# A change to a kernel

A Trainium2 kernel in raw Bass. Each change is traced through the code before it is run; then its result is given, and at the end why.

## The inputs

The reference program's inputs, by name, type and shape:

~~~text
L0_attn_h: float32 [4, 1024, 128]
L0_attn_ln_w: float32 [2, 128]
L0_attn_ln_b: float32 [2, 128]
L0_attn_Wk: float32 [2, 128, 128]
L0_attn_Wv: float32 [2, 128, 128]
L0_attn_Wr: float32 [2, 128, 128]
L0_attn_Wo: float32 [2, 128, 128]
L0_ffn_router_w: float32 [128, 8]
L0_ffn_router_b: float32 [8]
L0_ffn_w_c_fc: float32 [8, 128, 512]
L0_ffn_b_c_fc: float32 [8, 1, 512]
L0_ffn_w_gate: float32 [8, 128, 512]
L0_ffn_b_gate: float32 [8, 1, 512]
L0_ffn_w_c_proj: float32 [8, 512, 128]
L0_ffn_b_c_proj: float32 [8, 1, 128]
~~~

## The kernel

This version passes the check below. Parts that the changes do not touch are left out, as marked.

~~~python
from contextlib import ExitStack
import numpy as np
import concourse.bass as bass
from concourse import mybir
ALU = mybir.AluOpType
ACT = mybir.ActivationFunctionType
AX = mybir.AxisListType
F32 = mybir.dt.float32
F32R = mybir.dt.float32r
BF16 = mybir.dt.bfloat16
U32 = mybir.dt.uint32
P = 128
B, T, L = 4, 1024, 2
TILES = T // P
HT = TILES // 2
HALF = HT * P
QUARTERS = 4
QT = TILES // QUARTERS
E, K, H = 8, 2, 512
HC = H // P
CAP = int(1.2 * K * T // E)
COLS = CAP + CAP % 2
PART = 104
# ... lines 24 to 29 left out
LAST = B - 1
LAST_PART, LAST_ROW = divmod(CAP - 1, PART)
EPS = 1e-5
DECAY = 0.95
assert CAP <= COLS <= SLOTS and L == 2 and K == 2
# ... lines 35 to 76 stand in the diff
TENSOR_ROUTE = {2: [("turn", 4)], 3: [("turn", 5)], 4: [("logits", 0)], 5: [("logits", 1)], 8: [("count", 0)]}
SCALAR_MIX = {9: [("turned", 0)], 10: [("kr", 0)], 12: [("turned", 1)], 13: [("kr", 1)], 19: [("turned", 2)],
              20: [("kr", 2)], 21: [("turned", 3)], 23: [("kr", 3)]}
SCALAR_ROUTE = {2: [("turned", 4)], 4: [("turned", 5)], 6: [("lead", 0)]}
VECTOR_MIX = {6: [("norm", 0)], 9: [("norm", 1)], 11: [("mix", 0)], 14: [("mix", 1)], 15: [("add", 0), ("stats", 2)],
# ... lines 82 to 129 left out
def step(b, n):
    return nth(b, 4, n + 1) if n < 4 else nth(b, 2, n - 3)
# ... lines 132 to 137 left out
def later(b):
    return b > 0
def time_mix_moe(nc, h, ln_w, ln_b, Wk, Wv, Wr, Wo, router_w, router_b, w_fc, b_fc, w_gate, b_gate,
                 w_proj, b_proj, out):
    with ExitStack() as ctx:
        def sb(name, shape, dt=F32):
            return ctx.enter_context(nc.sbuf_tensor(name, shape, dt))
        def sem(name):
            return ctx.enter_context(nc.semaphore(name))
        ident = sb("ident", [P, P])
# ... lines 148 to 157 left out
        rbias_sb = sb("rbias_sb", [P, E])
        fc_hi = sb("fc_hi", [P, E, H], F32R)
        fc_lo = sb("fc_lo", [P, E, H], F32R)
# ... lines 161 to 167 stand in the diff
        x_in = sb("x_in", [P, 2, TILES, P])
        x_mid = sb("x_mid", [P, 2, TILES, P])
        normed = sb("normed", [P, TILES, P])
        stats = sb("stats", [P, 2, 3, TILES, 6])
        moments = sb("moments", [P, 2, 3, TILES, 2])
        shifted = sb("shifted", [P, 2, 3, TILES])
        rstd = sb("rstd", [P, 2, 3, TILES])
# ... lines 175 to 204 left out
        w_in = x_ln[:, 2:4, :, :]
# ... lines 206 to 215 left out
        tokens = w_mix[0:PART, :, :].rearrange("p w d -> p (w d)")
# ... lines 217 to 223 left out
        scale = [held[:, :].rearrange("p (j d) -> p j d", d=P) for held in (mixed, kv_sb)]
# ... lines 225 to 228 left out
        pair = [[ctx.enter_context(nc.psum_tensor(f"pair{i}{n}", [P, 512], F32)) for n in "gh"] for i in range(2)]
        ps_o = ctx.enter_context(nc.psum_tensor("ps_o", [P, 512], F32))
        bank = [ctx.enter_context(nc.psum_tensor(f"bank{i}", [P, 512], F32)) for i in range(3)]
        def sums(q):
            return (bank[2], bank[0], bank[1], pair[0][0])[q]
        def mix_banks(b, n):
# ... lines 235 to 248 stand in the diff
        expert_rows = [nc.dram_tensor(f"expert_rows{i}", [E * SLOTS, P], F32, kind="Internal").ap()
                       for i in range(2)]
        returned = nc.dram_tensor("returned", [K * T, P], F32, kind="Internal").ap()
        consts_made = sem("consts_made")
# ... lines 253 to 257 left out
        proj_in = sem("proj_in")
# ... lines 259 to 266 left out
        normed_made = [sem("normed_made"), sem("normed_made_last")]
        turned_ps = [sem("turned_ps"), sem("turned_ps_last")]
        turned_sb = [sem("turned_sb"), sem("turned_sb_last")]
# ... lines 270 to 274 left out
        kv_made = sem("kv_made")
        state_made = sem("state_made")
        mixed_made = sem("mixed_made")
        out_made = sem("out_made")
        x_added = sem("x_added")
        skip_made = sem("skip_made")
# ... lines 281 to 290 left out
        rows_made = sem("rows_made")
# ... lines 292 to 298 left out
        slots_loaded = [sem(f"slots_loaded{g}") for g in range(GROUPS)]
        slots_turned = sem("slots_turned")
# ... lines 301 to 309 stand in the diff
        prod_made = sem("prod_made")
        hidden_made = sem("hidden_made")
# ... lines 312 to 314 left out
        gathered = [sem(f"gathered{q}") for q in range(QUARTERS)]
# ... lines 316 to 348 left out
        out_stored = [sem(f"out_stored{q}") for q in range(QUARTERS)]
# ... lines 350 to 362 left out
        def _(sp):
            def load_x(b):
                if b >= 2:
# ... lines 366 to 373 stand in the diff
                for g in groups:
                    if g == 0:
                        sp.wait_ge(scattered, nth(b, 16 * TILES * K, 16 * TILES * K))
                        if later(b):
                            sp.wait_ge(slots_turned, nth(b - 1, GROUPS, GROUPS))
                        else:
                            sp.wait_ge(rows_zeroed, 16 * GROUPS)
                    elif g >= SLOT_RING:
                        sp.wait_ge(slots_turned, nth(b, GROUPS, g - SLOT_RING + 1))
                    sp.dma_start(slot_in[:, g % SLOT_RING, :, :], slot_view[g]).then_inc(slots_loaded[g], 16)
            def load_homes():
                sp.wait_ge(scattered, nth(LAST, 16 * TILES * K, 16 * TILES * K))
                with nc.allow_non_contiguous_dma("one number of each row"):
                    sp.dma_start(home_f[:, :], home_view).then_inc(home_in, 16)
                    sp.dma_start(gap_last[:, :], gap_view).then_inc(gap_in, 16)
            def blank_returned():
                sp.wait_ge(blank_made, 1)
# ... lines 391 to 414 left out
            def store_out(b, q):
                if b < LAST:
                    sp.wait_ge(y_normed, nth(b, QUARTERS, q + 1))
                else:
                    sp.wait_ge(last_normed, q + 1)
                done = picked[:, QT * q:QT * q + QT, 0, :] if b < LAST else y_out[:, QT * q:QT * q + QT, :]
                sp.dma_start(out_view[b][:, QT * q:QT * q + QT, :], done).then_inc(out_stored[q], 16)
# ... lines 422 to 443 left out
            for i, w in ((2, Wr), (3, Wo)):
                sp.dma_start(w_raw[:, L * i:L * i + L, :], w.rearrange("l e d -> e l d")).then_inc(mix_weights_in, 16)
            load_expert(0)
            load_expert(1)
            load_x(1)
            sp.dma_start(router_sb[:, :], router_w).then_inc(router_in, 16)
            sp.dma_start(rbias_sb[:, :], router_b.partition_broadcast(P)).then_inc(router_in, 16)
            sp.wait_ge(zeroed, 3)
# ... lines 452 to 479 stand in the diff
        def _(pe):
            def fill(stage, b, n, ps):
                for _ in range(FILL.get((stage, b, n), 0)):
                    nc.tensor.matmul(ps[:, :].rearrange("p (j d) -> p j d", d=P), ones[:, :],
                                     ones[:, :].rearrange("p (o d) -> p o d", o=1).to_broadcast([P, 4, P]),
                                     start=True, stop=True)
            def turn(b, n):
                last = n // 4
                between = banks_between(b)
                if not last and step(b, n) > between:
                    pe.wait_ge(r_copied, step(b, n) - between)
# ... lines 491 to 505 stand in the diff
                pe.wait_ge(normed_made[last], step(b, n))
                for j in range(HT):
                    mm = nc.tensor.transpose(ps[:, P * j:P * j + P], source[:, HT * (n % 2) + j, :], ident[:, :])
                mm.then_inc(turned_ps[last], 1)
            def kvr(b, n):
# ... lines 511 to 513 left out
                between = banks_between(b)
                ps_r, ps_k, ps_v = mix_banks(b, n)
                if c > between:
                    pe.wait_ge(k_copied, c - between)
# ... lines 518 to 520 left out
                pe.wait_ge(turned_sb[0], c)
                if n == 0 and b >= 2:
                    pe.wait_ge(rows_made, b)
                if n == 2 and b >= 2:
                    pe.wait_ge(x_added, step(b, 0))
                    pe.wait_ge(slots_copied, nth(b - 2, GROUPS, 5))
                nc.tensor.matmul(ps_k[:, :], w_mix[:, layer, :], normT[:, half], start=True, stop=True)\
# ... lines 528 to 534 stand in the diff
                if n == 0 and b >= 2:
                    pe.wait_ge(logits_copied, nth(b - 1, 2, 2))
                nc.tensor.matmul(ps_v[:, :], w_mix[:, L + layer, :], normT[:, half], start=True, stop=True)\
                  .then_inc(v_made, 1)
# ... lines 539 to 558 stand in the diff
                c = step(b, n)
                pe.wait_ge(mixed_made, c)
                if b > 1 and n % 2 == 0:
                    pe.wait_ge(k_copied, c + 1)
                elif b > 1:
                    pe.wait_ge(kv_made, c)
                for j in range(HT):
                    mm = nc.tensor.matmul(out_bank(b, n)[:, P * j:P * j + P],
                                          mixed[:, HALF * (n % 2) + P * j:HALF * (n % 2) + P * j + P],
                                          w_mix[:, 3 * L + n // 2, :], start=(b > 1), stop=True,
                                          skip_group_check=(b < 2))
                mm.then_inc(out_made, 1)
# ... lines 571 to 582 stand in the diff
                    mm = nc.tensor.matmul(route_banks(b)[2][:, E * t:E * t + E], route_turned(b)[:, P * t:P * t + P],
                                          router_sb[:, :], start=True, stop=True)
                mm.then_inc(logits_made, 1)
            def count(b, _):
                if later(b):
                    pe.wait_ge(x_added, mixed_by(b) - 1)
                    pe.wait_ge(slots_copied, nth(b - 1, GROUPS, 2))
                else:
                    pe.wait_ge(logits_copied, nth(b, 2, 2))
                pe.wait_ge(chosen_made, nth(b, 1, 1))
                counts = route_banks(b)[1][:, 0:TILES * K * E].rearrange("p (j k e) -> p j k e", k=K, e=E)
                nc.tensor.matmul(route_banks(b)[1][:, 0:TILES * K * E], upto[:, :],
                                 chosen[:, :, :, :].rearrange("p j k e -> p (j k e)"),
                                 start=True, stop=False, skip_group_check=True)
# ... lines 597 to 606 left out
                if b == LAST:
                    for j in range(TILES):
                        mm = nc.tensor.matmul(route_banks(b)[1][:, TILES * K * E:TILES * K * E + E], ones[:, :],
# ... lines 610 to 634 stand in the diff
                    pe.wait_ge(r_copied, mixed)
                    pe.wait_ge(turned_sb[1], step(b, 5))
                if g == 1:
                    pe.wait_ge(k_copied, mixed)
                    pe.wait_ge(x_added, mixed - 1)
                    pe.wait_ge(rows_made, b + 1)
                if g == 2:
                    pe.wait_ge(kv_made, mixed)
                    pe.wait_ge(x_added, mixed)
# ... lines 644 to 648 left out
                if g == 3 and b + 1 < B:
                    pe.wait_ge(turned_sb[1], step(b + 1, 5))
                if g == 4 and b + 1 < B:
                    pe.wait_ge(rows_made, b + 2)
                if g == 4 and b + 2 < B:
                    pe.wait_ge(x_added, step(b + 2, 0))
                pe.wait_ge(slots_loaded[g], nth(b, 16, 16))
                for j in range(4):
                    mm = nc.tensor.transpose(bank[g % 3][:, P * j:P * j + P], slot_x[:, g % SLOT_RING, j, :],
                                             ident[:, :])
                mm.then_inc(slots_turned, 1)
            def hidden_pair(b, e, j):
                c = e * HC + j
                cols = slice(e * SLOTS, e * SLOTS + COLS)
# ... lines 663 to 675 stand in the diff
                for which, (hi, lo, made) in enumerate(((gate_hi, gate_lo, g_made), (fc_hi, fc_lo, h_made))):
                    ps = pair[c % 2][which][:, 0:COLS]
                    nc.tensor.matmul(ps, hi[:, e, chunk], slotT_hi[:, cols], start=True, stop=False)
                    nc.tensor.matmul(ps, hi[:, e, chunk], slotT_lo[:, cols], start=False, stop=False)
                    nc.tensor.matmul(ps, lo[:, e, chunk], slotT_hi[:, cols], start=False, stop=True).then_inc(made, 1)
            def project(b, e, pieces):
                for piece in pieces:
                    c, part = divmod(piece, PARTS)
                    if piece == 0:
# ... lines 685 to 687 left out
                        else:
                            pe.wait_ge(proj_in, 16 * E)
                            pe.wait_ge(x_added, step(1, 3))
# ... lines 691 to 717 left out
            def add_spread(part):
# ... lines 719 to 725 left out
                rows = PART + E if part == LAST_PART else PART
# ... lines 727 to 780 left out
        def _(act):
            def turned(b, n):
                half = n % 2
                last = n // 4
                act.wait_ge(turned_ps[last], step(b, n))
# ... lines 786 to 791 left out
                if last and not later(b):
                    act.wait_ge(weights_turned, 1)
                tokens = slice(HALF * half, HALF * half + HALF)
                if not last:
                    nc.scalar.activation(normT[:, tokens], mix_banks(b, n)[0][:, :], ACT.Identity,
                                         bias=lnb_sb[:, n // 2:n // 2 + 1],
                                         scale=lnw_sb[:, n // 2:n // 2 + 1]).then_inc(turned_sb[0], 1)
# ... lines 799 to 805 stand in the diff
                if c > 2:
                    act.wait_ge(mixed_made, c - 2)
                if c > 2 and n % 2 == 0:
# ... lines 809 to 819 stand in the diff
                  .then_inc(gap_turned, 1)
            def added(b, n):
                last = (n + 2) // 4
                act.wait_ge(stats_made[last], step(b, n + 2))
                act.wait_ge(out_made, step(b, n))
                dst = x_mid if n < 2 else x_in
# ... lines 826 to 842 stand in the diff
                if c == 0 and not later(b):
                    act.wait_ge(small_in, 16 * 2)
                if c >= 2 or later(b):
                    act.wait_ge(prod_made, nth(b, POINTS, c - 1))
                nc.scalar.activation(gate_s[:, c % 2, :], pair[c % 2][0][:, 0:COLS], ACT.Identity,
                                     bias=bgate_sb[:, e, j:j + 1]).then_inc(g_copied, 1)
            def silu(b, e, i):
                act.wait_ge(prod_made, nth(b, POINTS, e * HC + 2 * i + 2))
                if e >= 2 or later(b):
# ... lines 852 to 863 stand in the diff
                nc.scalar.activation(oversT[:, HALF * half:HALF * half + HALF], bank[1][0:E, :], ACT.Copy)\
                  .then_inc(over_copied, 1)
# ... lines 866 to 897 left out
            for i in range(2):
                nc.scalar.activation(w_mix[:, 4 * i:4 * i + 4, :],
# ... lines 900 to 907 stand in the diff
                period(b)
            silu(B - 1, E - 1, 1)
        @block.vector
        def _(dve):
            def source_of(b, n):
                return (x_in, x_mid, x_in)[n // 2][:, b % 2, :, :]
            def stats_of(b, n):
                norm, half = divmod(n, 2)
                r, last = b % 2, n // 4
# ... lines 917 to 921 left out
                elif norm > 0:
                    dve.wait_ge(x_added, step(b, n - 2))
                if b >= 2:
                    dve.wait_ge(normed_made[last], step(b - 2, n))
# ... lines 926 to 929 left out
                i.then_inc(stats_made[last], 1)
                dve.wait_ge(stats_made[last], step(b, n))
                for j in range(HT * half, HT * half + HT):
                    i = nc.vector.bn_aggr(moments[:, r, norm, j, :], stats[:, r, norm, j, :])
                i.then_inc(moments_made[last], 1)
            def norm_of(b, n):
                norm, half = divmod(n, 2)
                r, last = b % 2, n // 4
                dve.wait_ge(rstd_made[last], step(b, n))
# ... lines 939 to 945 stand in the diff
                if b < 2 and n > 1:
                    dve.wait_ge(x_added, step(b, n - 2))
                dst = x_ln[:, b % RING, :, :] if last else normed
                for j in range(HT * half, HT * half + HT):
                    i = nc.vector.tensor_scalar(dst[:, j, :], source_of(b, n)[:, j, :], moments[:, r, norm, j, 0:1],
                                                rstd[:, r, norm, j:j + 1], ALU.subtract, ALU.mult)
                i.then_inc(normed_made[last], 1)
            def skip_sum(b, _):
                dve.wait_ge(x_added, step(b, 1))
                dve.wait_ge(normed_made[0], step(b, 1))
                nc.vector.tensor_tensor(x_in[:, b % 2, :, :], x_in[:, b % 2, :, :], x_mid[:, b % 2, :, :], ALU.add)\
                  .then_inc(skip_made, 1)
            def kv_of(b, n):
                lo, hi = HALF * (n % 2), HALF * (n % 2) + HALF
# ... lines 960 to 964 left out
            def scan_of(b, n):
                lo, hi = HALF * (n % 2), HALF * (n % 2) + HALF
# ... lines 967 to 975 left out
                nc.vector.scalar_tensor_tensor(mixed[:, lo:hi], mixed[:, lo:hi], 1.0, kv_sb[:, lo:hi],
                                               ALU.add, ALU.mult).then_inc(mixed_made, 1)
# ... lines 978 to 980 left out
            def add(b, n):
                layer, half = divmod(n, 2)
                tiles = slice(HT * half, HT * half + HT)
                src = x_in[:, b % 2, tiles, :]
                dve.wait_ge(out_made, step(b, n))
                if layer == 0:
                    if b >= 2:
                        dve.wait_ge(out_made, step(b - 2, 3))
# ... lines 989 to 998 stand in the diff
                nc.vector.tensor_tensor(slotT_lo[:, cols], bank[g % 3][:, :], slotT_hi[:, cols].bitcast(F32),
                                        ALU.subtract).then_inc(slots_copied, 1)
            def top(b, half):
                tiles = range(HT * half, HT * half + HT)
                dve.wait_ge(router_in, 16 * 2)
                dve.wait_ge(logits_made, nth(b, 2, half + 1 if later(b) else 2))
                if later(b):
                    dve.wait_ge(top_index_made, nth(b - 1, 2, half + 1))
                nc.vector.tensor_tensor(logit[:, HT * half:HT * half + HT, :],
# ... lines 1008 to 1010 left out
                                        ALU.add).then_inc(logits_copied, 1)
# ... lines 1012 to 1023 left out
            def choice(b, _):
# ... lines 1025 to 1043 left out
            def rows(b, _):
# ... lines 1045 to 1070 left out
                if b == LAST:
                    nc.vector.tensor_copy(firsts[:, :], route_banks(b)[1][:, TILES * K * E:TILES * K * E + E])\
# ... lines 1073 to 1079 stand in the diff
                for j in range(QT * q, QT * q + QT):
                    i = nc.vector.scalar_tensor_tensor(picked[:, j, 0, :], picked[:, j, 0, :],
                                                       share[:, b % RING, j, 0:1],
                                                       x_ln[:, b % RING, j, :], ALU.mult, ALU.add)
                i.then_inc(part_made, 1)
            def second_sum(b, q):
                dve.wait_ge(part_made, nth(b, QUARTERS, q + 1))
# ... lines 1087 to 1091 left out
            def sum_stats(b, q):
                dve.wait_ge(y_made, nth(b, QUARTERS, q + 1))
# ... lines 1094 to 1183 left out
            def scales_of(n):
                k, half = divmod(n, 2)
                tiles = slice(HT * half, HT * half + HT)
# ... lines 1187 to 1191 left out
            def last_stats(q):
                dve.wait_ge(summed, q + 1)
                for i in range(QT):
                    mm = nc.vector.bn_stats(stats[:, 0, 0, QT * q + i, :], sums(q)[:, P * i:P * i + P])
                mm.then_inc(last_stats_made, 1)
                dve.wait_ge(last_stats_made, q + 1)
                for j in range(QT * q, QT * q + QT):
                    mm = nc.vector.bn_aggr(last_moments[:, j, :], stats[:, 0, 0, j, :])
                mm.then_inc(last_moments_made, 1)
            def last_norm(q):
                dve.wait_ge(last_rstd_made, q + 1)
                dve.wait_ge(last_moments_made, q + 1)
                for i in range(QT):
                    j = QT * q + i
                    mm = nc.vector.tensor_scalar(y_out[:, j, :], sums(q)[:, P * i:P * i + P], last_moments[:, j, 0:1],
                                                 last_rstd[:, j:j + 1], ALU.subtract, ALU.mult)
                mm.then_inc(last_normed, 1)
# ... lines 1209 to 1242 left out
            for name, b, n in VECTOR_HEAD:
                stages[name](b, n)
            for b in range(B):
                period(b)
# ... lines 1247 to 1263 stand in the diff
                norm, half = divmod(n, 2)
                r, last = b % 2, n // 4
                tiles = slice(HT * half, HT * half + HT)
                pool.wait_ge(moments_made[last], step(b, n))
                nc.gpsimd.tensor_scalar(shifted[:, r, norm, tiles],
                                        moments[:, r, norm, tiles, 1:2].rearrange("p j o -> p (j o)"),
                                        EPS, None, ALU.add).then_inc(shifted_made[last], 1)
                pool.wait_ge(shifted_made[last], step(b, n))
                nc.gpsimd.tensor_tensor(rstd[:, r, norm, tiles], shifted[:, r, norm, tiles], power[:, 0:HT], ALU.pow)\
                  .then_inc(rstd_made[last], 1)
            def shares(b, _):
                pool.wait_ge(gap_turned, nth(b, 1, 1))
                if b >= RING:
                    pool.wait_ge(y_made, nth(b - RING, QUARTERS, QUARTERS))
# ... lines 1278 to 1282 left out
            def scatter(b, c):
# ... lines 1284 to 1311 left out
                    in_=o_sb[0:PART, c % OUT_RING, i, :], in_offset=None, bounds_check=K * T - 1, oob_is_err=False)\
                  .then_inc(sent_back[c % OUT_RING], 16)
# ... lines 1314 to 1325 stand in the diff
                if c == 0:
                    for i in range(OUT_RING):
                        pool.wait_ge(o_stored[i], 16 * stored(b, i))
                    if not later(b):
# ... lines 1330 to 1337 left out
            def final_rstd(b, q):
                tiles = slice(QT * q, QT * (q + 1))
                pool.wait_ge(y_moments_made, nth(b, QUARTERS, q + 1))
# ... lines 1341 to 1348 left out
            def rstd_of_last(q):
                tiles = slice(QT * q, QT * (q + 1))
                pool.wait_ge(last_moments_made, q + 1)
                nc.gpsimd.tensor_scalar(last_shifted[:, tiles],
                                        last_moments[:, tiles, 1:2].rearrange("p j o -> p (j o)"),
                                        EPS, None, ALU.add).then_inc(last_shifted_made, 1)
                pool.wait_ge(last_shifted_made, q + 1)
                nc.gpsimd.tensor_tensor(last_rstd[:, tiles], last_shifted[:, tiles], power[:, 0:QT], ALU.pow)\
                  .then_inc(last_rstd_made, 1)
# ... lines 1358 to 1398 left out
            nc.gpsimd.affine_select(out=upto[:, :], in_=upto[:, :], compare_op=ALU.is_ge, fill=0.0, base=0,
                                    pattern=[[1, P]], channel_multiplier=-1).then_inc(consts_made, 1)
            nc.gpsimd.iota(expert_id[:, :], pattern=[[0, TILES * K], [1, E]], base=0, channel_multiplier=0,
                           allow_small_or_imprecise_dtypes=True).then_inc(consts_made, 1)
            nc.gpsimd.iota(expert_base[:, :], pattern=[[0, TILES * K], [SLOTS, E]], base=-1, channel_multiplier=0,
                           allow_small_or_imprecise_dtypes=True).then_inc(consts_made, 1)
# ... lines 1405 to 1409 left out
            pool.wait_ge(consts_made, 6)
            for name, b, n in POOL_HEAD + POOL_FIRST:
                stages[name](b, n)
            for b in range(B):
                period(b)
            for i in range(PARTS):
# ... lines 1416 to 1425 stand in the diff
def kernel(**inputs):
    import concourse.bacc as bacc
# ... lines 1428 to 1438 left out
~~~

## The check

Each version is built for the chip and then run in the instruction-level simulator with its race detector on. The run must end, and the outputs must be finite and agree with the reference within bounds. A version can fail by a data race, a semaphore race, a deadlock, NaN or inf, wrong values, a read of memory that it has not written, or a refusal by the build. The simulator fills memory that was never written with NaN and refuses most reads of bytes that still belong to an earlier tile.

## Change 1, to the kernel above

~~~diff
--- before.py
+++ after.py
@@ -35,42 +35,41 @@
 RING = B
 OUT_RING = 3
 SLOT_RING = 3
-TENSOR_HEAD = [("turn", 0, 0), ("kvr", 0, 0), ("turn", 0, 1), ("split", 0, 0), ("kvr", 0, 1), ("carry", 0, 0),
-               ("out", 0, 0), ("carry", 0, 1), ("out", 0, 1), ("split", 0, 1), ("split", 1, 0), ("turn", 0, 2),
-               ("kvr", 0, 2), ("turn", 0, 3), ("carry", 0, 2), ("kvr", 0, 3), ("out", 0, 2), ("carry", 0, 3),
-               ("out", 0, 3), ("split", 1, 1), ("split", 2, 0), ("turn", 0, 4), ("turn", 0, 5), ("logits", 0, 0),
-               ("logits", 0, 1), ("turn", 1, 0), ("turn", 1, 1), ("kvr", 1, 0), ("count", 0, 0), ("split", 2, 1),
-               ("kvr", 1, 1), ("split", 3, 0), ("split", 3, 1), ("carry", 1, 0), ("out", 1, 0), ("carry", 1, 1),
-               ("out", 1, 1), ("split", 4, 0), ("split", 4, 1), ("turn", 1, 2), ("split", 5, 0), ("kvr", 1, 2),
-               ("split", 5, 1), ("turn", 1, 3), ("carry", 1, 2), ("kvr", 1, 3), ("out", 1, 2), ("split", 6, 0),
-               ("carry", 1, 3), ("out", 1, 3), ("split", 6, 1), ("split", 7, 0), ("split", 7, 1), ("slots", 0, 0),
+TENSOR_HEAD = [("carry", 0, 0), ("turn", 0, 0), ("carry", 0, 1), ("turn", 0, 1), ("kvr", 0, 0), ("kvr", 0, 1),
+               ("out", 0, 0), ("out", 0, 1), ("carry", 0, 2), ("turn", 0, 2), ("turn", 0, 3), ("kvr", 0, 2),
+               ("kvr", 0, 3), ("out", 0, 2), ("carry", 0, 3), ("out", 0, 3), ("turn", 0, 4), ("logits", 0, 0),
+               ("turn", 0, 5), ("turn", 1, 0), ("logits", 0, 1), ("turn", 1, 1), ("kvr", 1, 0),
+               ("count", 0, 0), ("kvr", 1, 1), ("carry", 1, 0), ("out", 1, 0), ("carry", 1, 1), ("out", 1, 1),
+               ("turn", 1, 2), ("turn", 1, 3), ("kvr", 1, 2), ("kvr", 1, 3), ("carry", 1, 2), ("out", 1, 2),
+               ("carry", 1, 3), ("out", 1, 3), ("slots", 0, 0), ("slots", 0, 1), ("slots", 0, 2)]
+SCALAR_HEAD = [("turned", 0, 0), ("turned", 0, 1), ("k", 0, 0), ("high", 0, 0), ("r", 0, 0), ("k", 0, 1),
+               ("high", 0, 1), ("r", 0, 1), ("high", 1, 0), ("added", 0, 0), ("high", 1, 1), ("added", 0, 1),
+               ("turned", 0, 2), ("turned", 0, 3), ("k", 0, 2), ("r", 0, 2), ("high", 2, 0), ("k", 0, 3),
+               ("high", 2, 1), ("r", 0, 3), ("added", 0, 2), ("added", 0, 3), ("turned", 0, 4), ("high", 3, 0),
+               ("turned", 0, 5), ("turned", 1, 0), ("high", 3, 1), ("turned", 1, 1), ("k", 1, 0),
+               ("lead", 0, 0), ("r", 1, 0), ("k", 1, 1), ("r", 1, 1), ("high", 4, 0), ("high", 4, 1),
+               ("high", 5, 0), ("high", 5, 1), ("added", 1, 0), ("added", 1, 1), ("turned", 1, 2),
+               ("turned", 1, 3), ("k", 1, 2), ("r", 1, 2), ("high", 6, 0), ("high", 6, 1), ("k", 1, 3),
+               ("r", 1, 3), ("high", 7, 0), ("high", 7, 1), ("added", 1, 2), ("added", 1, 3), ("slots", 0, 0),
                ("slots", 0, 1), ("slots", 0, 2)]
-SCALAR_HEAD = [("turned", 0, 0), ("high", 0, 0), ("kr", 0, 0), ("turned", 0, 1), ("low", 0, 0), ("kr", 0, 1),
-               ("high", 1, 0), ("added", 0, 0), ("low", 0, 1), ("added", 0, 1), ("low", 1, 0), ("turned", 0, 2),
-               ("kr", 0, 2), ("turned", 0, 3), ("kr", 0, 3), ("high", 2, 0), ("added", 0, 2), ("low", 1, 1),
-               ("added", 0, 3), ("low", 2, 0), ("turned", 0, 4), ("turned", 0, 5), ("turned", 1, 0),
-               ("turned", 1, 1), ("kr", 1, 0), ("lead", 0, 0), ("high", 3, 0), ("low", 2, 1), ("kr", 1, 1),
-               ("low", 3, 0), ("low", 3, 1), ("high", 4, 0), ("added", 1, 0), ("added", 1, 1), ("low", 4, 0),
-               ("low", 4, 1), ("high", 5, 0), ("turned", 1, 2), ("low", 5, 0), ("kr", 1, 2), ("low", 5, 1),
-               ("turned", 1, 3), ("high", 6, 0), ("kr", 1, 3), ("low", 6, 0), ("added", 1, 2), ("added", 1, 3),
-               ("low", 6, 1), ("high", 7, 0), ("low", 7, 0), ("low", 7, 1), ("slots", 0, 0), ("slots", 0, 1),
-               ("slots", 0, 2)]
 VECTOR_HEAD = [("stats", 0, 0), ("stats", 0, 1), ("norm", 0, 0), ("norm", 0, 1), ("kv", 0, 0), ("scan", 0, 0),
                ("kv", 0, 1), ("scan", 0, 1), ("stats", 0, 2), ("stats", 0, 3), ("norm", 0, 2), ("norm", 0, 3),
                ("stats", 1, 0), ("stats", 1, 1), ("kv", 0, 2), ("scan", 0, 2), ("kv", 0, 3), ("scan", 0, 3),
-               ("stats", 0, 4), ("stats", 0, 5), ("norm", 0, 4), ("norm", 0, 5), ("norm", 1, 0), ("norm", 1, 1),
-               ("top", 0, 0), ("top", 0, 1), ("choice", 0, 0), ("kv", 1, 0), ("scan", 1, 0), ("rows", 0, 0),
-               ("kv", 1, 1), ("scan", 1, 1), ("stats", 1, 2), ("stats", 1, 3), ("stats", 2, 0), ("stats", 2, 1),
-               ("norm", 1, 2), ("norm", 1, 3), ("kv", 1, 2), ("scan", 1, 2), ("kv", 1, 3), ("scan", 1, 3),
-               ("stats", 1, 4), ("stats", 1, 5), ("slots", 0, 0), ("slots", 0, 1), ("slots", 0, 2)]
-POOL_HEAD = [("rstd", 0, 0), ("rstd", 0, 1), ("rstd", 0, 2), ("rstd", 0, 3), ("skip", 0, 0), ("skip", 0, 1),
-             ("rstd", 1, 0), ("rstd", 1, 1), ("rstd", 0, 4), ("rstd", 0, 5), ("shares", 0, 0), ("scatter", 0, 0),
-             ("scatter", 0, 1), ("scatter", 0, 2), ("rstd", 1, 2), ("rstd", 1, 3), ("scatter", 0, 3),
+               ("stats", 0, 4), ("stats", 0, 5), ("norm", 0, 4), ("norm", 0, 5), ("norm", 1, 0),
+               ("norm", 1, 1), ("top", 0, 0), ("top", 0, 1), ("choice", 0, 0), ("rows", 0, 0), ("kv", 1, 0),
+               ("scan", 1, 0), ("kv", 1, 1), ("scan", 1, 1), ("stats", 1, 2), ("stats", 1, 3), ("low", 4, 0),
+               ("low", 4, 1), ("low", 5, 0), ("low", 5, 1), ("norm", 1, 2), ("norm", 1, 3), ("low", 6, 0),
+               ("kv", 1, 2), ("scan", 1, 2), ("low", 6, 1), ("kv", 1, 3), ("scan", 1, 3), ("low", 7, 0),
+               ("low", 7, 1), ("stats", 1, 4), ("stats", 1, 5), ("slots", 0, 0), ("slots", 0, 1),
+               ("slots", 0, 2)]
+POOL_HEAD = [("rstd", 0, 0), ("rstd", 0, 1), ("low", 0, 0), ("low", 0, 1), ("rstd", 0, 2), ("rstd", 0, 3),
+             ("low", 1, 0), ("low", 1, 1), ("rstd", 1, 0), ("rstd", 1, 1), ("low", 2, 0), ("low", 2, 1),
+             ("rstd", 0, 4), ("rstd", 0, 5), ("low", 3, 0), ("low", 3, 1), ("shares", 0, 0), ("scatter", 0, 0),
+             ("scatter", 0, 1), ("scatter", 0, 2), ("rstd", 1, 2), ("scatter", 0, 3), ("rstd", 1, 3),
              ("scatter", 0, 4), ("scatter", 0, 5), ("scatter", 0, 6), ("scatter", 0, 7), ("rstd", 1, 4),
              ("rstd", 1, 5)]
-SPLIT_ASIDE = (2, 4, 7, 9, 11, 13, 15)
-FILL = {("weights", 0, 0): 12, ("turn", 0, 0): 5, ("kvr", 0, 0): 5, ("kvr", 0, 1): 1,
-        ("kvr", 0, 2): 4, ("kvr", 0, 3): 1, ("turn", 0, 4): 2, ("turn", 0, 5): 2}
+LOW_BY_POOL = 4
+FILL = {("weights", 0, 0): 12, ("turn", 0, 0): 1, ("turn", 0, 4): 5}
 TENSOR_MIX = {9: [("turn", 0)], 10: [("kvr", 0)], 12: [("turn", 1)], 13: [("kvr", 1)], 14: [("out", 0)],
               17: [("out", 1)], 18: [("turn", 2)], 20: [("kvr", 2)], 21: [("turn", 3)], 22: [("kvr", 3)],
               24: [("out", 2)], 26: [("out", 3)]}
@@ -161,7 +160,6 @@
         gate_hi = sb("gate_hi", [P, E, H], F32R)
         gate_lo = sb("gate_lo", [P, E, H], F32R)
         proj_sb = sb("proj_sb", [P, E, HC, P])
-        minus = sb("minus", [P, P], F32R)
         bfc_sb = sb("bfc_sb", [P, E, HC])
         bgate_sb = sb("bgate_sb", [P, E, HC])
         bproj_sb = sb("bproj_sb", [P, E, P])
@@ -235,14 +233,14 @@
             if banks_between(b) == 2 and n % 2:
                 return pair[0][0], pair[0][1], pair[1][0]
             return bank
-        def split_bank(e, which):
-            return ps_o if 2 * e + which in SPLIT_ASIDE else pair[1][1]
         def out_bank(b, n):
             if b >= 2:
                 return bank[1 + n % 2]
+            if b == 0:
+                return (pair[1][1], ps_o)[n % 2]
             return mix_banks(b, n)[2]
         def route_banks(b):
-            return (ps_o,) * 3 if b == 0 else bank
+            return (pair[1][1], ps_o, pair[1][1]) if b == 0 else bank
         def route_turned(b):
             return picked[:, HT:TILES, :, :].rearrange("p j k d -> p (j k d)") if b == 0 else normT
         slot_rows = nc.dram_tensor("slot_rows", [ROWS, P + 2], F32, kind="Internal").ap()
@@ -301,9 +299,8 @@
         slots_high = sem("slots_high")
         slots_copied = sem("slots_copied")
         weights_high = sem("weights_high")
-        minus_made = sem("minus_made")
-        weights_apart = sem("weights_apart")
-        weights_split = sem("weights_split")
+        pool_low_made = sem("pool_low_made")
+        vector_low_made = sem("vector_low_made")
         g_made = sem("g_made")
         h_made = sem("h_made")
         g_copied = sem("g_copied")
@@ -366,8 +363,10 @@
                     sp.wait_ge(normed_made[1], nth(b - 2, 2, 2))
                 sp.dma_start(x_in[:, b % 2, :, :], h_view[b]).then_inc(x_loaded[b % 2], 16)
             def load_expert(e):
-                if e >= 2:
-                    sp.wait_ge(weights_apart, 2 * (e - 1))
+                if 2 <= e < LOW_BY_POOL + 2:
+                    sp.wait_ge(pool_low_made, 2 * (e - 1))
+                elif e >= 2:
+                    sp.wait_ge(vector_low_made, 2 * (e - 1 - LOW_BY_POOL))
                 sp.dma_start(w_in[:, e % 2, 0:HC, :], w_gate[e].rearrange("p (j d) -> p j d", d=P)).then_inc(expert_weights_in[e % 2], 16)
                 sp.dma_start(w_in[:, e % 2, HC:2 * HC, :], w_fc[e].rearrange("p (j d) -> p j d", d=P)).then_inc(expert_weights_in[e % 2], 16)
             def load_slots(b, groups):
@@ -452,28 +451,30 @@
             for g in range(GROUPS):
                 sp.dma_start(slot_view[g], slot_in[:, 0, :, :]).then_inc(rows_zeroed, 16)
             load_expert(2)
-            load_expert(3)
             with nc.allow_non_contiguous_dma("per-feature columns"):
                 sp.dma_start(bfc_sb[:, :, :], b_fc.rearrange("e a (c p) -> p e (a c)", p=P)).then_inc(small_in, 16)
                 sp.dma_start(bgate_sb[:, :, :], b_gate.rearrange("e a (c p) -> p e (a c)", p=P)).then_inc(small_in, 16)
             sp.dma_start(bproj_sb[:, :, :], b_proj.rearrange("e a d -> (e a d)").partition_broadcast(P))\
               .then_inc(bproj_in, 16)
-            for e in range(E):
+            load_expert(3)
+            for e in range(HC):
                 sp.dma_start(proj_sb[:, e, :, :], w_proj[e].rearrange("(c p) d -> p c d", p=P)).then_inc(proj_in, 16)
             load_expert(4)
+            for e in range(HC, E):
+                sp.dma_start(proj_sb[:, e, :, :], w_proj[e].rearrange("(c p) d -> p c d", p=P)).then_inc(proj_in, 16)
+            load_expert(5)
             load_x(2)
-            for e in range(5, E):
-                load_expert(e)
+            load_expert(6)
+            load_expert(7)
             load_slots(0, range(GROUPS))
             for b in range(B):
                 period(b)
             for q in range(QUARTERS):
                 load_picks(q)
             store_out(LAST - 1, QUARTERS - 2)
-            for q in range(QUARTERS - 1):
+            for q in range(QUARTERS):
                 store_out(LAST, q)
             store_out(LAST - 1, QUARTERS - 1)
-            store_out(LAST, QUARTERS - 1)
             for q in range(QUARTERS):
                 sp.wait_ge(out_stored[q], nth(B, 16, 0))
         @block.tensor
@@ -491,15 +492,15 @@
                 if n == 0 and b >= 2:
                     pe.wait_ge(turned_sb[1], step(b - 1, 5))
                     pe.wait_ge(slots_copied, nth(b - 2, GROUPS, 4))
-                if n == 4 and not later(b):
-                    pe.wait_ge(weights_split, 5)
+                if n >= 4 and not later(b):
+                    pe.wait_ge(x_added, step(b, n - 2))
                 if n == 4 and later(b):
                     pe.wait_ge(r_copied, mixed_by(b))
                     pe.wait_ge(slots_copied, nth(b - 1, GROUPS, 1))
-                if n == 5:
+                if n == 5 and later(b):
                     pe.wait_ge(turned_sb[1], step(b, 4))
                 source = x_ln[:, b % RING, :, :] if last else normed
-                ps = (route_banks(b) if last else mix_banks(b, n))[0]
+                ps = route_banks(b)[n - 4 if b == 0 else 0] if last else mix_banks(b, n)[0]
                 if b == 0 and n == 1:
                     pe.wait_ge(weights_copied, 2)
                 fill("turn", b, n, ps)
@@ -528,7 +529,7 @@
                   .then_inc(k_made, 1)
                 if c > between:
                     pe.wait_ge(kv_made, c - between)
-                if b < 2 and c > between:
+                if b == 1 and n > 1:
                     pe.wait_ge(x_added, c - between)
                 if n == 2 and b >= 2:
                     pe.wait_ge(x_added, step(b, 1))
@@ -539,20 +540,18 @@
                 nc.tensor.matmul(ps_r[:, :], w_mix[:, 2 * L + layer, :], normT[:, half], start=True, stop=True)\
                   .then_inc(r_made, 1)
             def carry(b, n):
-                c = step(b, n)
-                pe.wait_ge(kv_made, c)
+                if b == 1:
+                    pe.wait_ge(kv_made, step(b, n))
                 if n == 0:
                     pe.wait_ge(x_loaded[b], 16)
-                if n > 1 and b == 0:
-                    pe.wait_ge(skip_made, n - 1)
-                elif n > 1:
+                if n > 1:
                     pe.wait_ge(x_added, step(b, n - 2))
                 ps = out_bank(b, n)
                 for j in range(HT):
                     t = HT * (n % 2) + j
                     nc.tensor.matmul(ps[:, P * j:P * j + P], ident[:, :], x_in[:, b, t, :],
                                      start=(j == 0), stop=False, skip_group_check=True)
-                    if n > 1 and b > 0:
+                    if n > 1:
                         nc.tensor.matmul(ps[:, P * j:P * j + P], ident[:, :], x_mid[:, b, t, :],
                                          start=False, stop=False, skip_group_check=True)
             def out(b, n):
@@ -571,12 +570,10 @@
             def logits(b, half):
                 pe.wait_ge(router_in, 16 * 2)
                 pe.wait_ge(turned_sb[1], step(b, 4 + half))
-                if not later(b):
-                    pe.wait_ge(turned_sb[1], step(b, 5))
-                elif half == 0:
+                if later(b) and half == 0:
                     pe.wait_ge(x_added, mixed_by(b))
                     pe.wait_ge(slots_copied, nth(b - 1, GROUPS, 3))
-                else:
+                elif later(b):
                     pe.wait_ge(logits_copied, nth(b, 2, 1))
                 for j in range(HT):
                     t = HT * half + j
@@ -610,25 +607,7 @@
                                               chosen[:, j, 0, :], start=False, stop=(j == TILES - 1),
                                               skip_group_check=True)
                 mm.then_inc(counts_made, 1)
-            def split(e, which):
-                hi = (gate_hi, fc_hi)[which]
-                if e == 0 and which == 0:
-                    pe.wait_ge(minus_made, 1)
-                if which == 0:
-                    pe.wait_ge(weights_high, e + 1)
-                k = 2 * e + which
-                same = [i for i in range(k) if (i in SPLIT_ASIDE) == (k in SPLIT_ASIDE)]
-                if same:
-                    pe.wait_ge(weights_split, same[-1] + 1)
-                if k in SPLIT_ASIDE and e > 2:
-                    pe.wait_ge(rows_made, 1)
-                ps = split_bank(e, which)
-                nc.tensor.matmul(ps[:, :].rearrange("p (j d) -> p j d", d=P), ident[:, :], w_in[:, e % 2, HC * which:HC * which + HC, :],
-                                 start=True, stop=False)
-                nc.tensor.matmul(ps[:, :], minus[:, :], hi[:, e, :], start=False, stop=True)\
-                  .then_inc(weights_apart, 1)
-            stages = {"turn": turn, "kvr": kvr, "out": out, "logits": logits, "count": count, "split": split,
-                      "carry": carry}
+            stages = {"turn": turn, "kvr": kvr, "out": out, "logits": logits, "count": count, "carry": carry}
             def turn_slots(b, g):
                 mixed = min(step(b + 1, 3), 4 * B)
                 if g == 0:
@@ -663,13 +642,12 @@
                 chunk = slice(P * j, P * j + P)
                 if j == 0:
                     pe.wait_ge(slots_copied, nth(b, GROUPS, (e * SLOTS + COLS - 1) // (4 * P) + 1))
-                    if not later(b):
-                        pe.wait_ge(weights_split, 2 * (e + 1))
                 if c == 0 and not later(b):
                     for read in (r_copied, k_copied, kv_made):
                         pe.wait_ge(read, nth(1, 4, 4))
                     pe.wait_ge(rows_made, 1)
-                    pe.wait_ge(weights_split, 2 * E)
+                    pe.wait_ge(pool_low_made, 2 * LOW_BY_POOL)
+                    pe.wait_ge(vector_low_made, 2 * (E - LOW_BY_POOL))
                     pe.wait_ge(x_added, step(1, 3))
                 if c >= 2 or later(b):
                     pe.wait_ge(prod_made, nth(b, POINTS, c - 1))
@@ -799,7 +777,7 @@
                 else:
                     nc.scalar.activation(route_turned(b)[:, tokens], route_banks(b)[0][:, :], ACT.Copy)\
                       .then_inc(turned_sb[1], 1)
-            def kr(b, n):
+            def k_of(b, n):
                 half = slice(HALF * (n % 2), HALF * (n % 2) + HALF)
                 c = step(b, n)
                 act.wait_ge(k_made, c)
@@ -809,11 +787,17 @@
                     act.wait_ge(state_made, c - 1)
                 nc.scalar.activation(kv_sb[:, half], mix_banks(b, n)[1][:, :], ACT.Copy, scale=(1.0 - DECAY) / 2)\
                   .then_inc(k_copied, 1)
+            def r_of(b, n):
+                half = slice(HALF * (n % 2), HALF * (n % 2) + HALF)
+                c = step(b, n)
                 act.wait_ge(r_made, c)
                 if c > 2:
                     act.wait_ge(out_made, c - 2)
                 nc.scalar.activation(mixed[:, half], mix_banks(b, n)[0][:, :], ACT.Tanh, scale=0.5)\
                   .then_inc(r_copied, 1)
+            def kr(b, n):
+                k_of(b, n)
+                r_of(b, n)
             def lead(b, _):
                 act.wait_ge(gap_made, nth(b, 1, 1))
                 nc.scalar.activation(gaps[:, b, :, :].rearrange("p j o -> p (j o)"), gap[:, :], ACT.Tanh, scale=0.5)\
@@ -826,17 +810,17 @@
                 nc.scalar.activation(dst[:, b, HT * (n % 2):HT * (n % 2) + HT, :],
                                      out_bank(b, n)[:, :].rearrange("p (j d) -> p j d", d=P), ACT.Copy)\
                   .then_inc(x_added, 1)
-            stages = {"turned": turned, "kr": kr, "lead": lead, "added": added}
+            stages = {"turned": turned, "kr": kr, "k": k_of, "r": r_of, "lead": lead, "added": added}
             def copy_slots(b, g):
                 act.wait_ge(slots_turned, nth(b, GROUPS, g + 1))
                 if later(b):
                     act.wait_ge(h_made, nth(b - 1, POINTS, HC * min(E, (4 * P * (g + 1) - 1) // SLOTS + 1)))
                 nc.scalar.activation(slotT_hi[:, 4 * P * g:4 * P * g + 4 * P], bank[g % 3][:, :], ACT.Copy)\
                   .then_inc(slots_high, 1)
-            def high(e, _):
+            def high(e, which):
                 act.wait_ge(expert_weights_in[e % 2], 32 * (e // 2 + 1))
-                nc.scalar.activation(gate_hi[:, e, :].rearrange("p (j d) -> p j d", d=P), w_in[:, e % 2, 0:HC, :], ACT.Copy)
-                nc.scalar.activation(fc_hi[:, e, :].rearrange("p (j d) -> p j d", d=P), w_in[:, e % 2, HC:2 * HC, :], ACT.Copy).then_inc(weights_high, 1)
+                nc.scalar.activation((gate_hi, fc_hi)[which][:, e, :].rearrange("p (j d) -> p j d", d=P),
+                                     w_in[:, e % 2, HC * which:HC * which + HC, :], ACT.Copy).then_inc(weights_high, 1)
             def gate_copy(b, e, j):
                 c = e * HC + j
                 act.wait_ge(g_made, nth(b, POINTS, c + 1))
@@ -852,12 +836,7 @@
                     act.wait_ge(o_made, nth(b, E, e - 1))
                 nc.scalar.activation(hidden[:, e % 2, 2 * i:2 * i + 2, 0:COLS], prod[:, e % 2, 2 * i:2 * i + 2, :],
                                      ACT.Silu).then_inc(hidden_made, 1)
-            def low(e, which):
-                act.wait_ge(weights_apart, 2 * e + which + 1)
-                nc.scalar.activation((gate_lo, fc_lo)[which][:, e, :], split_bank(e, which)[:, :], ACT.Copy)\
-                  .then_inc(weights_split, 1)
             stages["high"] = high
-            stages["low"] = low
             stages["slots"] = copy_slots
             def copy_over(half):
                 act.wait_ge(over_turned, half + 1)
@@ -900,8 +879,6 @@
                                      pair[0][i][:, :].rearrange("p (w d) -> p w d", w=4), ACT.Copy)\
                   .then_inc(weights_copied, 1)
             act.wait_ge(ln_in, 32)
-            act.wait_ge(consts_made, 6)
-            nc.scalar.activation(minus[:, :], ident[:, :], ACT.Copy, scale=-1.0).then_inc(minus_made, 1)
             for name, b, n in SCALAR_HEAD:
                 stages[name](b, n)
             for b in range(B):
@@ -939,7 +916,8 @@
                 if not last and step(b, n) > 2:
                     dve.wait_ge(turned_ps[0], step(b, n) - 2)
                 if n == 4 and b == 2:
-                    dve.wait_ge(weights_apart, 2 * E)
+                    dve.wait_ge(pool_low_made, 2 * LOW_BY_POOL)
+                    dve.wait_ge(vector_low_made, 2 * (E - LOW_BY_POOL))
                 if last and b >= RING:
                     dve.wait_ge(y_made, nth(b - RING, QUARTERS, QUARTERS))
                 dve.wait_ge(moments_made[last], step(b, n))
@@ -989,10 +967,16 @@
                         dve.wait_ge(normed_made[0], step(b - 2, 2 + half))
                     dst = x_mid[:, b % 2, tiles, :]
                 else:
-                    dve.wait_ge(skip_made, b + 1)
+                    dve.wait_ge(skip_made, b - 1)
                     dst = src
                 nc.vector.tensor_tensor(dst, src, out_bank(b, n)[:, :].rearrange("p (j d) -> p j d", d=P), ALU.add)\
                   .then_inc(x_added, 1)
+            def low_of(e, which):
+                dve.wait_ge(weights_high, 2 * e + which + 1)
+                nc.vector.tensor_tensor((gate_lo, fc_lo)[which][:, e, :].rearrange("p (j d) -> p j d", d=P),
+                                        w_in[:, e % 2, HC * which:HC * which + HC, :],
+                                        (gate_hi, fc_hi)[which][:, e, :].rearrange("p (j d) -> p j d", d=P).bitcast(F32),
+                                        ALU.subtract).then_inc(vector_low_made, 1)
             def slots_low(b, g):
                 cols = slice(4 * P * g, 4 * P * g + 4 * P)
                 dve.wait_ge(slots_high, nth(b, GROUPS, g + 1))
@@ -1073,7 +1057,7 @@
                       .then_inc(firsts_copied, 1)
                 nc.vector.tensor_copy(row_to[:, :], row_f[:, 1, :]).then_inc(rows_made, 1)
             stages = {"stats": stats_of, "norm": norm_of, "kv": kv_of, "scan": scan_of, "mix": mix, "skip_sum": skip_sum, "add": add, "top": top,
-                      "choice": choice, "rows": rows, "slots": slots_low}
+                      "choice": choice, "rows": rows, "slots": slots_low, "low": low_of}
             def first_sum(b, q):
                 dve.wait_ge(gathered[q], nth(b, 16 * K * QT, 16 * K * QT))
                 dve.wait_ge(share_made, nth(b, 1, 1))
@@ -1247,17 +1231,17 @@
             copy_out(B - 1, E - 1)
             final_norm(LAST - 1, QUARTERS - 2)
             last_stats(0)
+            last_stats(1)
+            last_norm(0)
+            last_norm(1)
             first_sum(LAST - 1, QUARTERS - 1)
             second_sum(LAST - 1, QUARTERS - 1)
-            last_stats(1)
             last_stats(2)
+            last_stats(3)
             sum_stats(LAST - 1, QUARTERS - 1)
-            last_norm(0)
-            last_stats(3)
-            last_norm(1)
             last_norm(2)
+            last_norm(3)
             final_norm(LAST - 1, QUARTERS - 1)
-            last_norm(3)
         @block.gpsimd
         def _(pool):
             def rstd_of(b, n):
@@ -1314,12 +1298,13 @@
             def scatter_tile(b, j):
                 for c in range(K * j, K * j + K):
                     scatter(b, c)
-            def skip(b, half):
-                tiles = slice(HT * half, HT * half + HT)
-                pool.wait_ge(x_added, step(b, half))
-                nc.gpsimd.tensor_tensor(x_in[:, b, tiles, :], x_in[:, b, tiles, :], x_mid[:, b, tiles, :], ALU.add)\
-                  .then_inc(skip_made, 1)
-            stages = {"rstd": rstd_of, "shares": shares, "scatter": scatter_tile, "skip": skip}
+            def low_of(e, which):
+                pool.wait_ge(weights_high, 2 * e + which + 1)
+                nc.gpsimd.tensor_tensor((gate_lo, fc_lo)[which][:, e, :].rearrange("p (j d) -> p j d", d=P),
+                                        w_in[:, e % 2, HC * which:HC * which + HC, :],
+                                        (gate_hi, fc_hi)[which][:, e, :].rearrange("p (j d) -> p j d", d=P).bitcast(F32),
+                                        ALU.subtract).then_inc(pool_low_made, 1)
+            stages = {"rstd": rstd_of, "shares": shares, "scatter": scatter_tile, "low": low_of}
             def gather(b, c):
                 j, k = divmod(c, K)
                 q = j // QT
@@ -1416,10 +1401,9 @@
                 send_back(E - 2, i)
             for c in range(K * QT * (QUARTERS - 1), K * TILES):
                 gather(LAST - 1, c)
-            for q in range(QUARTERS - 1):
+            for q in range(QUARTERS):
                 rstd_of_last(q)
             final_rstd(LAST - 1, QUARTERS - 1)
-            rstd_of_last(QUARTERS - 1)
 _INPUTS = ["L0_attn_h", "L0_attn_ln_w", "L0_attn_ln_b", "L0_attn_Wk", "L0_attn_Wv", "L0_attn_Wr", "L0_attn_Wo",
            "L0_ffn_router_w", "L0_ffn_router_b", "L0_ffn_w_c_fc", "L0_ffn_b_c_fc", "L0_ffn_w_gate",
            "L0_ffn_b_gate", "L0_ffn_w_c_proj", "L0_ffn_b_c_proj"]
~~~

### Trace

1. Hunks in order.
- Schedule lists: new orders; `split` stages go; `k`, `r` stages appear; `low` moves to Pool (e 0-3) and Vector (e 4-7); `LOW_BY_POOL = 4`; FILL is smaller.
- `minus` goes from SBUF.
- `out_bank(0, n)` becomes `(pair[1][1], ps_o)[n % 2]`; `route_banks(0)` becomes `(pair[1][1], ps_o, pair[1][1])`.
- Semaphores: `pool_low_made`, `vector_low_made` replace three.
- SP: `load_expert` waits, load order, tail store order.
- PE: waits and bank index in `turn`; waits in `kvr`, `carry`, `logits`; `split` removed; waits in `hidden_pair`.
- ACT: `kr` divided; `high` per half, two increments per expert; `low` and the `minus` setup removed.
- DVE: waits in `norm_of` and `add`; `low_of`; tail order.
- Pool: `skip` replaced by `low_of`; tail order.

2. Does the early `carry(0, 0)` write a busy bank? It waits `x_loaded[0] >= 16` and writes pair[1][1] with `start=(j == 0)`. Batch 0 mixing uses `bank` for even n and pair[0][0], pair[0][1], pair[1][0] for odd n. The weight copy reads `pair[0][i]`. So pair[1][1] is outside those, and `carry(0, 1)` takes ps_o. `out(0, n)` runs with `start=(b > 1)`, False, and adds onto the bits that carry set. No clash appears in the printed lines.

3. `carry(0, 2)` reuses pair[1][1]. It waits `x_added >= step(0, 0)` = 1, which `added(0, 0)` raises after reading that bank and after `stats_made[0] >= 3`. It multiplies ident by x_in and then by x_mid, replacing Pool's skip sum. `carry(0, 3)` waits 2. `added(0, 2)` writes x_in tiles 0-3 after `out_made >= 3`, so after carry's reads. The removed Pool skip leaves `skip_made` with DVE increments only; `add` at b=2 waits `b - 1` = 1 and at b=3 waits 2, matching one increment per skip_sum.

4. Is the narrowed wait in `kvr` enough? At b=0, ps_v is no longer an out bank, and `kv_made >= c - between` covers its reader. `kvr(1, 0)` and `kvr(1, 1)` follow batch 0, whose out banks lie elsewhere. `kvr(1, 2)` (c=7) waits `x_added >= 5`, for out_bank(1, 0). Since kvr(1, 1) precedes carry(1, 0) in the list, between must be 2. Closed.

5. `turn(0, 4)`: `ps = route_banks(b)[n - 4 if b == 0 else 0]`, index 0, is pair[1][1]. Its wait is `x_added >= step(0, 2)` = 3, so `added(0, 2)` has emptied the bank. `turn(0, 5)`: index 1, ps_o, wait 4. Both writes are protected.

6. Which bank does the reader of `turn(0, 5)` take? `turned` in its `last` branch is printed as context: `nc.scalar.activation(route_turned(b)[:, tokens], route_banks(b)[0][:, :], ACT.Copy)`. For both n=4 and n=5 that is pair[1][1]. With n=5, tokens is 512:1024, yet the transposes of x_ln tiles 4-7 are in ps_o. Before the change all three entries were ps_o, so index 0 was right; the new writer index has no matching reader index.

7. Contents of pair[1][1] when `turned(0, 5)` reads: PE order is turn(0, 4), logits(0, 0), turn(0, 5). The bank holds tiles 0-3 transposed, with columns 0-31 replaced by logits(0, 0), since `E * t` for t=0..3 lands there through `route_banks(b)[2]`. All 512 columns are written and finite. So route_turned columns 512:1024 receive tokens 0-511 (32 columns spoiled) instead of tokens 512-1023.

8. Could that read be a race instead? logits(0, 0) waits `turned_sb[1] >= 1`, after ACT's first read. `turned(0, 5)` waits `turned_ps[1] >= 2`, raised by turn(0, 5), and the Trainium skill's tensor engine page says MATMULs complete in program order, so logits(0, 0) has landed. logits(0, 1) waits `turned_sb[1] >= 2`. `top` waits `logits_made >= 2`. The wrong read is fully ordered. `count` later starts over in ps_o, where only PE's unread transposes stand.

9. Consequence: logits(0, 1) multiplies route_turned tiles 4-7 by router_sb. Tokens 512-1023 of batch 0 get the logits of tokens 0-511 (32 of them garbage). `top`, `choice`, `count`, `rows` then choose experts, places and shares from these. Half a batch is sent to other tokens' experts, and capacity drops shift too. The values remain finite.

10. Does anything hang before? Weight ring: load_expert(2) waits `pool_low_made >= 2`, (3) 4, (4) 6, (5) 8; (6) waits `vector_low_made >= 2*(6-1-4)` = 2, (7) 4. Pool order gives low(0) after rstd(0, 1), low(1) after rstd(0, 3), low(2) after rstd(1, 1), low(3) after rstd(0, 5). ACT reaches high(2, 0) after r(0, 2), when low(0) needs only high(0), already issued. high(4) and high(5) need pool 6 and 8, which precede `shares`. DVE low(4) follows stats(1, 3), needing out(1, 1), independent of high(6). high(6, 0) needs low(4); low(6, 0) stands before kv(1, 2), with ACT's high(6, 0) straight after r(1, 2). high(7) needs low(5), which DVE has before norm(1, 2). No cycle.

11. Counts: `weights_high` rises once per half, and both lows wait `2e + which + 1`; highs are issued in that order. Low finishing implies high finished with w_in, so the reload is ordered. `hidden_pair` waits 8 and 8, matching 2*4 each. `norm_of` at b=2, n=4 waits both before x_ln slots 2:4 overwrite w_in.

12. Legality: Pool's `low_of` touches SBUF only and `.bitcast(F32)` matches the form in `slots_low`. Removing `minus` frees space. Could the removed `consts_made` wait on ACT matter? It served `minus` alone in the printed lines.

13. Tail: DVE and Pool both put the last batch's four quarters ahead of the final quarter of LAST-1; `rstd_of_last(q)` waits moments q+1, given by last_stats(q), which wait only `summed`. The lines for `summed` are partly left out. SP stores follow the same order. No cycle is visible.

14. Weighing: banks, ring and counts are ordered. One fault is certain on every schedule: turn(0, 5) writes ps_o while `turned(0, 5)` reads pair[1][1]. It gives ordered, finite, wrong routing for half of batch 0, so the forecast is a mismatch with the reference.

Verdict before the run: it gives wrong values (chance of passing: 4 in 100).

### Result

The version deadlocked.

~~~text
DeadlockException: Deadlock detected!
simulate(): machine quiescent with 24 timeline(s) still parked — deadlock:
  core 0 I-109: parked on SemWait { wait: SyncWait { sync_type: semaphore, id: 173, ant_name: Some("o_copied"), wait_mode: sem_ge_imm, wait_value: Some(1), wait_reg: None }, receive_overhead_ns: 0 }
  core 0 I-2706: parked on SemWait { wait: SyncWait { sync_type: semaphore, id: 170, ant_name: Some("prod_made"), wait_mode: sem_ge_imm, wait_value: Some(8), wait_reg: None }, receive_overhead_ns: 8 }
  core 0 I-3807: parked on SemWait { wait: SyncWait { sync_type: semaphore, id: 119, ant_name: Some("rstd_made"), wait_mode: sem_ge_imm, wait_value: Some(9), wait_reg: None }, receive_overhead_ns: 11 }
  core 0 I-5222: parked on SemWait { wait: SyncWait { sync_type: semaphore, id: 115, ant_name: Some("moments_made"), wait_mode: sem_ge_imm, wait_value: Some(9), wait_reg: None }, receive_overhead_ns: 35 }
[cut]
~~~

## Trying a fix

The message, cut after four timelines, shows `rstd_made` awaited at 9 and `moments_made` at 9. `step(2, 0)` is 4*2+0+1 = 9, so Vector stands in `norm_of(2, 0)` and Pool in `rstd_of(2, 0)`. Only `stats_of` raises `moments_made[0]`: the new `VECTOR_HEAD` runs it for batches 0 and 1, n 0 to 3, which gives 8. The change dropped `("stats", 2, 0)` and `("stats", 2, 1)` from that list; `prod_made` at 8 and `o_copied` at 1 likely wait behind Vector. A repair must supply both stages once, after `("stats", 1, 3)`. The head's end, before `slots`, holds up no `low` stage. Comparing the other head lists shows no other lost stage. The bank mismatch of step 6 is separate and certain, so `turned` gets the index that `turn` uses.

~~~diff
--- before.py
+++ after.py
@@ -61,5 +61,6 @@
                ("low", 4, 1), ("low", 5, 0), ("low", 5, 1), ("norm", 1, 2), ("norm", 1, 3), ("low", 6, 0),
                ("kv", 1, 2), ("scan", 1, 2), ("low", 6, 1), ("kv", 1, 3), ("scan", 1, 3), ("low", 7, 0),
-               ("low", 7, 1), ("stats", 1, 4), ("stats", 1, 5), ("slots", 0, 0), ("slots", 0, 1),
+               ("low", 7, 1), ("stats", 1, 4), ("stats", 1, 5), ("stats", 2, 0), ("stats", 2, 1),
+               ("slots", 0, 0), ("slots", 0, 1),
                ("slots", 0, 2)]
 POOL_HEAD = [("rstd", 0, 0), ("rstd", 0, 1), ("low", 0, 0), ("low", 0, 1), ("rstd", 0, 2), ("rstd", 0, 3),
@@ -776,5 +777,5 @@
                                          scale=lnw_sb[:, n // 2:n // 2 + 1]).then_inc(turned_sb[0], 1)
                 else:
-                    nc.scalar.activation(route_turned(b)[:, tokens], route_banks(b)[0][:, :], ACT.Copy)\
+                    nc.scalar.activation(route_turned(b)[:, tokens], route_banks(b)[n - 4 if b == 0 else 0][:, :], ACT.Copy)\
                       .then_inc(turned_sb[1], 1)
             def k_of(b, n):
~~~

The two stages raise `moments_made[0]` to 10, so Pool's `rstd_of(2, 0)` and Vector's `norm_of(2, 0)` can go on. `load_x(2)` needs `norm(0, 5)` and, through `load_expert(5)`, `pool_low_made` at 8; both come without these stages, so no new cycle forms. `turned(0, 5)` now reads `ps_o`, and `count` follows it through `logits_copied`. The remaining risk is a race in the reordered tail or in left-out lines that the deadlock hid; a pass is more likely. Chance of passing: 77 in 100.

The patched version passed the check.

The run confirms that the patched version ends and agrees with the reference; it was not run on a chip. The patch cures the hang and takes back only the loss of the two `stats` entries. The index in `turned` was never run alone: the code supports it, but no run shows by itself the wrong values that it removes. That `prod_made` and `o_copied` wait behind Vector rests on left-out lines.

## Why change 1 failed

The rule comes from the code and the message: a wait needs increments that reach its value. Before the change the two removed entries stood in VECTOR_HEAD ahead of `("norm", 1, 2)` and supplied them. A chip would be harmed too (not run): the Trainium skill's page on debugging hangs lists unsatisfiable semaphore waits as a cause of a kernel hang.

The trace in hindsight. Step 1 recorded the lists as "new orders" and so assumed that each was a permutation apart from the stages it named. Step 10 then looked for cycles in the head only and never compared the entries. VECTOR_MIX still opens with `6: [("norm", 0)], 9: [("norm", 1)]`, while its printed part offers stats only from `("stats", 2)`. A count of `moments_made` increments against the first wait of the steady loop would have shown the hang.

The bank mismatch of steps 6 to 9 is real in the code, but the hang kept that run from reaching the output comparison. The patched version does not have it: it reads `route_banks(b)[n - 4 if b == 0 else 0]`. Step 14 was wrong to treat it as what the check meets first, and wrong to call the counts ordered.

Step 13 misread the tail on Vector. There `first_sum` and `second_sum` of the final quarter of LAST-1 stand before `last_stats(2)`, and its `sum_stats` stands before `last_norm(2)`. Only its `final_norm` comes after all four quarters of the last batch.

To carry over. When a hand-written stage schedule is rewritten, compare the old and new lists as sets of entries before studying their order. For every dropped entry, count its semaphore increments against the first later wait that needs them, in the head or in the steady loop.
